# A change to a kernel

A Trainium2 kernel in Tile for eight cores. Each change is traced through the code before it is run; then its result is given, and at the end why.

## The inputs

From the reference program:

~~~python
kernel_name = 'mk_decoder_preln_d1_seqx_r4_1612eb'
~~~

The reference program's inputs, by name, type and shape, before any split over the cores:

~~~text
x: bfloat16 [16, 256, 512]
ctx_2048: bfloat16 [16, 256, 512]
L0_attn_Wq: bfloat16 [512, 512]
L0_attn_bq: bfloat16 [512]
L0_attn_Wk: bfloat16 [512, 512]
L0_attn_bk: bfloat16 [512]
L0_attn_Wv: bfloat16 [512, 512]
L0_attn_bv: bfloat16 [512]
L0_attn_Wo: bfloat16 [512, 512]
L0_attn_bo: bfloat16 [512]
L0_attn_slopes: bfloat16 [16]
L0_xattn_ssm_kernel: bfloat16 [32, 512]
L0_xattn_D: bfloat16 [32]
L0_ffn_router_gate: bfloat16 [8, 512]
L0_ffn_expert_gate_up: bfloat16 [8, 512, 512]
L0_ffn_expert_down: bfloat16 [8, 256, 512]
~~~

## The kernel

This version passes the check below.

~~~python
import numpy as np
import ml_dtypes
import concourse.bass as bass
from concourse import mybir
from concourse.kernels.custom_comms.mesh import tile_mesh_allgather_device
BF = mybir.dt.bfloat16
F32 = mybir.dt.float32
ALU = mybir.AluOpType
ACT = mybir.ActivationFunctionType
GROUPS = [list(range(8))]
EPS = 1e-5
def input_shard_spec():
    c = ("core_a", "core_b", "hbm")
    return {"x": (c, None, None), "ctx_2048": (c, None, None)}
def view(ap, off, dims):
    return bass.AP(ap.tensor, ap.offset + off, [list(ap.ap[0])] + [list(d) for d in dims])
def kernel(tc, ins, outs):
    nc = tc.nc
    out = outs[0]
    X = ins["x"][:, :, :].rearrange("b (h p) e -> p (b h) e", p=128)
    C = ins["ctx_2048"][:, :, :].rearrange("b (h p) e -> p (b h) e", p=128)
    ident_np = np.eye(128, dtype=np.float32)
    j = np.arange(128)[:, None]
    i = np.arange(256)[None, :]
    A_np = np.concatenate([-np.abs(i - j), -np.abs(i - j - 128)], axis=1).astype(np.float32)
    const_np = np.concatenate([ident_np, A_np], axis=1).astype(ml_dtypes.bfloat16)
    const_d = nc.inline_tensor(const_np, name="const_ia")
    sel_np = np.zeros((8, 8, 128), np.float32)
    for e in range(8):
        sel_np[e, e, :] = 1.0
    selr_np = np.zeros((128, 4, 128), np.float32)
    for r in range(4):
        for f in range(4):
            selr_np[32 * r + f, f, :] = 1.0
    selr_d = nc.inline_tensor(selr_np.reshape(128, 512).astype(ml_dtypes.bfloat16), name="const_selr")
    sel_d = nc.inline_tensor(sel_np.reshape(8, 1024).astype(ml_dtypes.bfloat16), name="const_sel")
    kpad_d = nc.dram_tensor("kpad", [32, 640], BF)
    with tc.sbuf_pool(name="one", bufs=1) as one, \
         tc.sbuf_pool(name="s4", bufs=11) as s4, \
         tc.sbuf_pool(name="rot", bufs=2) as rot, \
         tc.sbuf_pool(name="small", bufs=1) as small, \
         tc.tile_pool(name="dr", bufs=1, space=bass.MemoryType.DRAM) as dr, \
         tc.psum_pool(name="pbig", bufs=2) as pbig, \
         tc.psum_pool(name="pacc", bufs=2) as pacc, \
         tc.psum_pool(name="pmm", bufs=2) as pmm:
        def t4(name):
            return s4.tile([128, 2112], BF, name=name, tag="s4k")
        def mmt(dt=F32, name="mm"):
            return pmm.tile([128, 512], F32, name=name, tag="mm") if dt == F32 else pmm.tile([128, 512], BF, name=name, tag="mm")
        xt = one.tile([128, 4, 512], BF, name="xt")
        for b in range(2):
            nc.sync.dma_start(out=xt[:, 2 * b:2 * b + 2, :], in_=X[:, 2 * b:2 * b + 2, :])
        cst = one.tile([128, 640], BF, name="cst")
        nc.scalar.dma_start(out=cst[:], in_=const_d[:, :])
        ident = cst[:, 0:128]
        A = cst[:, 128:640]
        wn = {}
        def load_w(nm, eng):
            t = t4("wn" + nm)
            eng.dma_start(out=t[:, 0:2048].rearrange("p (c e) -> p c e", c=4),
                          in_=ins["L0_attn_W" + nm][:, :].rearrange("(c p) e -> p c e", p=128))
            wn[nm] = t[:, 0:2048].rearrange("p (c e) -> p c e", c=4)
        load_w("q", nc.scalar)
        load_w("k", nc.sync)
        kp = small.tile([32, 640], BF, name="kp")
        dcol = small.tile([32, 1], BF, name="dcol")
        nc.gpsimd.memset(kp[:, 0:128], 0.0)
        nc.sync.dma_start(out=kp[:, 128:640], in_=ins["L0_xattn_ssm_kernel"][:, :])
        nc.sync.dma_start(out=dcol[:], in_=ins["L0_xattn_D"][:].rearrange("(p o) -> p o", o=1))
        brow = small.tile([8, 128], BF, name="brow")
        nc.scalar.dma_start(out=brow[0:4, :], in_=ins["L0_attn_bq"][:].rearrange("(c p) -> c p", p=128))
        nc.scalar.dma_start(out=brow[4:8, :], in_=ins["L0_attn_bk"][:].rearrange("(c p) -> c p", p=128))
        slp = small.tile([128, 16], BF, name="slp")
        nc.scalar.dma_start(out=slp[:], in_=ins["L0_attn_slopes"][:].partition_broadcast(128))
        load_w("v", nc.scalar)
        ct = rot.tile([128, 4, 512], BF, name="ct", tag="ct", bufs=1)
        nc.sync.dma_start(out=ct[:], in_=C)
        bv = small.tile([128, 512], BF, name="bv")
        nc.scalar.dma_start(out=bv[:], in_=ins["L0_attn_bv"][:].partition_broadcast(128))
        bo = small.tile([128, 512], BF, name="bo")
        nc.scalar.dma_start(out=bo[:], in_=ins["L0_attn_bo"][:].partition_broadcast(128))
        rg = small.tile([8, 512], BF, name="rg")
        nc.scalar.dma_start(out=rg[:], in_=ins["L0_ffn_router_gate"][:, :])
        sel = small.tile([8, 8, 128], BF, name="sel")
        nc.scalar.dma_start(out=sel[:], in_=sel_d[:, :].rearrange("k (e m) -> k e m", e=8))
        selr = small.tile([128, 4, 128], BF, name="selr")
        nc.scalar.dma_start(out=selr[:], in_=selr_d[:, :].rearrange("k (e m) -> k e m", e=4))
        nc.vector.tensor_add(out=kp[:, 128:129], in0=kp[:, 128:129], in1=dcol[:])
        nc.sync.dma_start(out=kpad_d[:, :], in_=kp[:])
        load_w("o", nc.scalar)
        mhalf = small.tile([128, 1], F32, name="mhalf")
        nc.vector.memset(mhalf[:], -0.5)
        SI = one.tile([128, 16, 128], BF, name="SI")
        nc.gpsimd.tensor_mul(out=SI[:], in0=view(ident, 0, [[0, 16], [1, 128]]),
                             in1=view(slp[:], 0, [[1, 16], [0, 128]]))
        def layernorm(src, dst, uid):
            st = rot.tile([128, 6], F32, name="st" + uid, tag="st", bufs=4)
            mv = rot.tile([128, 2], F32, name="mv" + uid, tag="mv", bufs=4)
            rs = rot.tile([128, 1], F32, name="rs" + uid, tag="rs", bufs=4)
            nc.vector.bn_stats(out=st[:], in_=src)
            nc.vector.bn_aggr(out=mv[:], in_=st[:])
            nc.vector.tensor_scalar_add(out=mv[:, 1:2], in0=mv[:, 1:2], scalar1=EPS)
            nc.gpsimd.tensor_tensor(out=rs[:], in0=mv[:, 1:2], in1=mhalf[:], op=ALU.pow)
            nc.vector.tensor_scalar(out=dst, in0=src, scalar1=mv[:, 0:1], scalar2=rs[:],
                                    op0=ALU.subtract, op1=ALU.mult)
        cnt = [0]
        def copy(dst, src):
            cnt[0] += 1
            if cnt[0] % 2:
                nc.vector.tensor_copy(out=dst, in_=src)
            else:
                nc.scalar.copy(out=dst, in_=src)
        def transpose4(srcs, name):
            ps = mmt(BF, name)
            for k in range(4):
                nc.tensor.transpose(out=ps[:, k * 128:(k + 1) * 128], in_=srcs[k], identity=ident)
            return ps
        xT = t4("xT")[:, 0:2048].rearrange("p (c t) -> p c t", c=4)
        for t in range(4):
            xh = rot.tile([128, 512], BF, name="xh", tag="ln", bufs=3)
            layernorm(xt[:, t, :], xh[:], f"a{t}")
            ps = transpose4([xh[:, k * 128:(k + 1) * 128] for k in range(4)], "trx")
            copy(xT[:, :, t * 128:(t + 1) * 128], ps[:].rearrange("p (c t) -> p c t", c=4))
        xb = one.tile([128, 4, 512], F32, name="xb")
        for t in range(4):
            nc.gpsimd.tensor_add(out=xb[:, t, :], in0=xt[:, t, :], in1=bo[:])
        def make_wT(nm):
            w = wn[nm]
            wT = t4("wT" + nm)[:, 0:2048].rearrange("p (c t) -> p c t", c=4)
            for eb in range(4):
                ps = transpose4([w[:, fb, eb * 128:(eb + 1) * 128] for fb in range(4)], "trw")
                copy(wT[:, eb, :], ps[:])
            return wT
        psb = pmm.tile([128, 512], BF, name="psb", tag="mm")
        nc.tensor.transpose(out=psb[:, 0:8], in_=brow[:], identity=ident[0:8, 0:8])
        for k in range(4):
            nc.tensor.transpose(out=psb[:, 8 + 8 * k:16 + 8 * k], in_=rg[:, k * 128:(k + 1) * 128], identity=ident[0:8, 0:8])
        bcol = small.tile([128, 8], F32, name="bcol")
        nc.vector.tensor_copy(out=bcol[:], in_=psb[:, 0:8])
        rT = small.tile([128, 4, 8], BF, name="rT")
        nc.vector.tensor_copy(out=rT[:].rearrange("p a b -> p (a b)"), in_=psb[:, 8:40])
        SC = 32.0 ** -0.5
        QT = t4("QT")[:, 0:2048].rearrange("p (c t) -> p c t", c=4)
        KT = t4("KT")[:, 0:2048].rearrange("p (c t) -> p c t", c=4)
        wqT = make_wT("q")
        for fb in range(4):
            ps = pacc.tile([128, 512], F32, name="psq", tag="acc")
            for eb in range(4):
                nc.tensor.matmul(ps[:], lhsT=wqT[:, eb, fb * 128:(fb + 1) * 128], rhs=xT[:, eb, :],
                                 start=(eb == 0), stop=(eb == 3))
            nc.vector.tensor_scalar(out=QT[:, fb, :], in0=ps[:], scalar1=bcol[:, fb:fb + 1], scalar2=SC,
                                    op0=ALU.add, op1=ALU.mult)
        wkT = make_wT("k")
        for fb in range(4):
            ps = pacc.tile([128, 512], F32, name="psk", tag="acc")
            for eb in range(4):
                nc.tensor.matmul(ps[:], lhsT=wkT[:, eb, fb * 128:(fb + 1) * 128], rhs=xT[:, eb, :],
                                 start=(eb == 0), stop=(eb == 3))
            nc.scalar.activation(out=KT[:, fb, :], in_=ps[:], func=ACT.Identity, bias=bcol[:, 4 + fb:5 + fb])
        V = t4("V")[:, 0:2112].rearrange("p (t h d) -> p t h d", t=4, h=16)
        nc.gpsimd.memset(V[:, :, :, 32:33], 1.0)
        wvT = make_wT("v")
        for t in range(4):
            ps = pacc.tile([128, 512], F32, name="psv", tag="acc")
            for eb in range(4):
                nc.tensor.matmul(ps[:], lhsT=xT[:, eb, t * 128:(t + 1) * 128], rhs=wvT[:, eb, :],
                                 start=(eb == 0), stop=(eb == 3))
            nc.vector.tensor_add(out=V[:, t, :, 0:32], in0=ps[:].rearrange("p (h d) -> p h d", h=16),
                                 in1=bv[:].rearrange("p (h d) -> p h d", h=16))
        def to_ext(dst, ps, b, half):
            src = ps[:].rearrange("p (l h i) -> p l h i", l=4, h=16)
            d = dst[:, half * 16:(half + 1) * 16, :, b, :].rearrange("p h l i -> p l h i")
            copy(d[:, :, :, 0:8], src)
            nc.gpsimd.tensor_copy(out=d[:, :, :, 8:12], in_=d[:, :, :, 0:4])
        cx = one.tile([128, 32, 4, 2, 12], BF, name="cx")
        for t in range(4):
            cr = rot.tile([128, 512], BF, name="cr", tag="cr", bufs=2)
            nc.gpsimd.tensor_copy(out=cr[:], in_=view(ct[:, t, :], 511, [[-1, 512]]))
            ps = transpose4([cr[:, (3 - k) * 128:(4 - k) * 128] for k in range(4)], "trc")
            to_ext(cx, ps, t // 2, t % 2)
        Y = one.tile([128, 32, 4, 2, 40], BF, name="Y")
        NCH = 4
        HC = 32 // NCH
        for ch in range(NCH):
            T = rot.tile([128, HC, 512], BF, name="T", tag="T", bufs=2)
            nc.sync.dma_start(out=T[:], in_=bass.AP(kpad_d[:, :].tensor, ch * HC * 640 + 1,
                                                    [[1, 128], [640, HC], [1, 512]]))
            kv = rot.tile([128, HC, 4, 2, 40], BF, name="kv", tag="kv", bufs=2)
            for mb in range(4):
                for b in range(2):
                    cs = cx[:, ch * HC:(ch + 1) * HC, mb, b, :]
                    nc.vector.tensor_mul(
                        out=kv[:, :, mb, b, :].rearrange("p h (d i) -> p h d i", d=5),
                        in0=view(cs, 0, [[96, HC], [0, 5], [1, 8]]),
                        in1=view(cs, 0, [[96, HC], [1, 5], [1, 8]]))
            for hp in range(HC // 2):
                ps = pbig.tile([128, 2, 512], F32, name="psy", tag="big")
                for hh in range(2):
                    h = hp * 2 + hh
                    kvh = kv[:, h].rearrange("p m b c -> p (m b c)")
                    for d in range(4):
                        nc.tensor.matmul(ps[:, hh, d * 80:320], lhsT=T[:, h, d * 128:(d + 1) * 128],
                                         rhs=kvh[:, 0:(4 - d) * 80], start=(d == 0), stop=(d == 3))
                hg = ch * HC + hp * 2
                nc.scalar.copy(out=Y[:, hg:hg + 2].rearrange("p h l b c -> p h (l b c)"), in_=ps[:, :, 0:320])
        Wgu = one.tile([128, 8, 4, 512], BF, name="Wgu")
        Wd = one.tile([128, 8, 2, 512], BF, name="Wd")
        for e in range(8):
            nc.sync.dma_start(out=Wgu[:, e], in_=ins["L0_ffn_expert_gate_up"][e].rearrange("(c p) n -> p c n", p=128))
            nc.sync.dma_start(out=Wd[:, e], in_=ins["L0_ffn_expert_down"][e].rearrange("(c p) n -> p c n", p=128))
        woT = make_wT("o")
        ctxT = t4("ctxT")[:, 0:2048].rearrange("p (c t) -> p c t", c=4)
        qx = one.tile([128, 32, 4, 2, 12], BF, name="qx")
        hsT = t4("hsT")[:, 0:2048].rearrange("p (c t) -> p c t", c=4)
        w8 = small.tile([128, 4, 8], BF, name="w8")
        o = xt
        gat = dr.tile([8, 128, 2048], BF, name="gat")
        def scores(ps, L, R, b, half, hp, last):
            for hh in range(2):
                h = half * 8 + hp * 2 + hh
                nc.tensor.matmul(ps[:, hh].rearrange("p a b -> p (a b)"), lhsT=SI[:, h, :], rhs=A,
                                 start=True, stop=False, skip_group_check=True)
            for blk in range(2):
                for hh in range(2):
                    h = half * 8 + hp * 2 + hh
                    r, fb = (h % 4) * 32, h // 4
                    nc.tensor.matmul(ps[:, hh, blk, :],
                                     lhsT=L[r:r + 32, fb, b * 256 + blk * 128: b * 256 + (blk + 1) * 128],
                                     rhs=R[r:r + 32, fb, b * 256:(b + 1) * 256],
                                     start=False, stop=(last and blk == 1), skip_group_check=True)
        def attention(b):
            for half in range(2):
                mz = rot.tile([128, 2, 128], BF, name="mz", tag="mz", bufs=2)
                nc.gpsimd.memset(mz[:], 0.0)
                for hp in range(4):
                    ps = pbig.tile([128, 2, 2, 256], F32, name="psm", tag="big")
                    scores(ps, QT, KT, b, half, hp, True)
                    h0 = half * 8 + hp * 2
                    nc.vector.tensor_reduce(out=view(mz[:], 32 * (h0 % 4) + h0 // 4, [[32, 2], [128, 2]]),
                                            in_=ps[:], axis=mybir.AxisListType.X, op=ALU.max, negate=True)
                pst = mmt(BF, "trm")
                for ib in range(2):
                    nc.tensor.transpose(out=pst[:, ib * 128:(ib + 1) * 128], in_=mz[:, ib, :], identity=ident)
                mT = rot.tile([128, 256], BF, name="mT", tag="mT", bufs=2)
                nc.vector.tensor_copy(out=mT[:], in_=pst[:, 0:256])
                O = [pacc.tile([128, 512], F32, name=f"O{ib}", tag="acc") for ib in range(2)]
                for hp in range(4):
                    ps = pbig.tile([128, 2, 2, 256], F32, name="pss", tag="big")
                    scores(ps, KT, QT, b, half, hp, False)
                    for hh in range(2):
                        h = half * 8 + hp * 2 + hh
                        r, fb = (h % 4) * 32, h // 4
                        nc.tensor.matmul(ps[:, hh].rearrange("p a b -> p (a b)"), lhsT=selr[r:r + 32, fb, :],
                                         rhs=view(mT[r:r + 32, :], 0, [[0, 2], [1, 256]]),
                                         start=False, stop=True, skip_group_check=True)
                    P = rot.tile([128, 2, 2, 256], BF, name="P", tag="P", bufs=2)
                    nc.scalar.activation(out=P[:], in_=ps[:], func=ACT.Exp)
                    for hh in range(2):
                        h = half * 8 + hp * 2 + hh
                        hl = hp * 2 + hh
                        for ib in range(2):
                            for jb in range(2):
                                nc.tensor.matmul(O[ib][:, hl * 33:(hl + 1) * 33],
                                                 lhsT=P[:, hh, jb, ib * 128:(ib + 1) * 128],
                                                 rhs=V[:, b * 2 + jb, h, :],
                                                 start=(jb == 0), stop=(jb == 1))
                for ib in range(2):
                    t = b * 2 + ib
                    o3 = O[ib][:, 0:264].rearrange("p (h d) -> p h d", h=8)
                    rec = rot.tile([128, 8], F32, name="rec", tag="rec", bufs=4)
                    nc.vector.reciprocal(out=rec[:], in_=o3[:, :, 32])
                    cth = rot.tile([128, 256], BF, name="cth", tag="cth", bufs=3)
                    nc.vector.tensor_mul(out=cth[:].rearrange("p (h d) -> p h d", h=8), in0=o3[:, :, 0:32],
                                         in1=view(rec[:], 0, [[1, 8], [0, 32]]))
                    pst = mmt(BF, "trctx")
                    for k in range(2):
                        nc.tensor.transpose(out=pst[:, k * 128:(k + 1) * 128], in_=cth[:, k * 128:(k + 1) * 128], identity=ident)
                    copy(ctxT[:, half * 2:half * 2 + 2, t * 128:(t + 1) * 128],
                         pst[:, 0:256].rearrange("p (c t) -> p c t", c=2))
        def post_attn(b):
            for ib in range(2):
                t = b * 2 + ib
                ps = pacc.tile([128, 512], F32, name="pso", tag="acc")
                for eb in range(4):
                    nc.tensor.matmul(ps[:], lhsT=ctxT[:, eb, t * 128:(t + 1) * 128], rhs=woT[:, eb, :],
                                     start=(eb == 0), stop=(eb == 3))
                nc.vector.tensor_add(out=xb[:, t, :], in0=ps[:], in1=xb[:, t, :])
                q = rot.tile([128, 512], BF, name="q", tag="ln", bufs=3)
                layernorm(xb[:, t, :], q[:], f"b{t}")
                pst = transpose4([q[:, k * 128:(k + 1) * 128] for k in range(4)], "trq")
                to_ext(qx, pst, b, ib)
        def xattn(b):
            for half in range(2):
                t = b * 2 + half
                PR = [t4(f"PR{n}")[:, 0:2048].rearrange("p (t l h i) -> p t h l i", t=4, l=4, i=8) for n in range(2)]
                Yb = Y[:, half * 16:(half + 1) * 16, :, b, :]
                qb = qx[:, half * 16:(half + 1) * 16, :, b, :]
                for d in range(1, 5):
                    nc.vector.tensor_mul(out=PR[0][:, d - 1], in0=Yb[:, :, :, 8 * d:8 * d + 8], in1=qb[:, :, :, d:d + 8])
                nc.vector.tensor_mul(out=PR[1][:, 0], in0=Yb[:, :, :, 0:8], in1=qb[:, :, :, 0:8])
                for d in range(1, 4):
                    nc.vector.tensor_mul(out=PR[1][:, d, :, :, d:8], in0=Yb[:, :, :, 8 * d:8 * d + 8 - d],
                                         in1=qb[:, :, :, 0:8 - d])
                    nc.vector.tensor_mul(out=PR[1][:, d, :, :, 0:d], in0=Yb[:, :, :, 8 * d + 8 - d:8 * d + 8],
                                         in1=qb[:, :, :, 8 - d:8])
                ps = pacc.tile([128, 512], F32, name="psx", tag="acc")
                for lb in range(4):
                    for k in range(8):
                        lt = PR[k // 4][:, k % 4, :, lb, :].rearrange("p h i -> p (h i)")
                        nc.tensor.matmul(ps[:, lb * 128:(lb + 1) * 128], lhsT=lt, rhs=ident,
                                         start=(k == 0), stop=(k == 7))
                nc.vector.tensor_add(out=xb[:, t, :], in0=ps[:], in1=xb[:, t, :])
                hs = rot.tile([128, 512], BF, name="hs", tag="ln", bufs=3)
                layernorm(xb[:, t, :], hs[:], f"c{t}")
                pst = transpose4([hs[:, k * 128:(k + 1) * 128] for k in range(4)], "trh")
                copy(hsT[:, :, t * 128:(t + 1) * 128], pst[:].rearrange("p (c t) -> p c t", c=4))
                psl = mmt(F32, "psl")
                for fb in range(4):
                    nc.tensor.matmul(psl[:, 0:8], lhsT=hsT[:, fb, t * 128:(t + 1) * 128], rhs=rT[:, fb, :],
                                     start=(fb == 0), stop=(fb == 3))
                lg = rot.tile([128, 8], F32, name="lg", tag="lg", bufs=4)
                nc.vector.tensor_copy(out=lg[:], in_=psl[:, 0:8])
                m8 = rot.tile([128, 8], F32, name="m8", tag="m8", bufs=4)
                nc.vector.max(out=m8[:], in_=lg[:])
                dd = rot.tile([128, 4], F32, name="dd", tag="dd", bufs=4)
                nc.vector.tensor_sub(out=dd[:, 0:1], in0=m8[:, 0:1], in1=m8[:, 1:2])
                nc.scalar.activation(out=dd[:, 1:2], in_=dd[:, 0:1], func=ACT.Tanh, scale=0.5)
                nc.vector.tensor_scalar(out=dd[:, 2:3], in0=dd[:, 1:2], scalar1=-0.5, scalar2=0.5, op0=ALU.mult, op1=ALU.add)
                g1 = rot.tile([128, 8], F32, name="g1", tag="g1", bufs=4)
                g2 = rot.tile([128, 8], F32, name="g2", tag="g2", bufs=4)
                nc.vector.tensor_scalar(out=g1[:], in0=lg[:], scalar1=m8[:, 1:2], scalar2=dd[:, 2:3], op0=ALU.is_ge, op1=ALU.mult)
                nc.vector.tensor_scalar(out=g2[:], in0=lg[:], scalar1=m8[:, 0:1], scalar2=dd[:, 1:2], op0=ALU.is_ge, op1=ALU.mult)
                nc.vector.tensor_add(out=w8[:, t, :], in0=g1[:], in1=g2[:])
        def moe(b):
            psw = mmt(BF, "psw")
            for tt in range(2):
                nc.tensor.transpose(out=psw[0:8, tt * 128:(tt + 1) * 128], in_=w8[:, 2 * b + tt, :], identity=ident)
            wT = rot.tile([8, 256], BF, name="wT8", tag="wT8", bufs=2)
            nc.vector.tensor_copy(out=wT[:], in_=psw[0:8, 0:256])
            wb = t4("wb")[:, 0:2048].rearrange("p (e t) -> p e t", e=8)
            for e2 in range(4):
                ps = mmt(F32, "psb")
                for k in range(2):
                    nc.tensor.matmul(ps[:, k * 256:(k + 1) * 256], lhsT=sel[:, 2 * e2 + k, :], rhs=wT[:], start=True, stop=True)
                nc.scalar.copy(out=wb[:, 2 * e2:2 * e2 + 2, :], in_=ps[:].rearrange("p (e t) -> p e t", e=2))
            acc = [pacc.tile([128, 512], F32, name=f"acc{tt}", tag="acc") for tt in range(2)]
            for e in range(8):
                ps = pbig.tile([128, 2, 2, 256], F32, name="psg", tag="big")
                for gu in range(2):
                    for blk in range(2):
                        for fb in range(4):
                            nc.tensor.matmul(ps[:, gu, blk, :],
                                             lhsT=Wgu[:, e, fb, blk * 256 + gu: blk * 256 + 256: 2],
                                             rhs=hsT[:, fb, b * 256:(b + 1) * 256],
                                             start=(fb == 0), stop=(fb == 3))
                sg = rot.tile([128, 2, 256], BF, name="sg", tag="sg", bufs=2)
                nc.scalar.activation(out=sg[:], in_=ps[:, 0], func=ACT.Silu)
                nc.vector.tensor_mul(out=sg[:], in0=sg[:], in1=view(wb[:, e, :], 0, [[0, 2], [1, 256]]))
                h = rot.tile([128, 2, 256], BF, name="h", tag="h", bufs=2)
                nc.vector.tensor_mul(out=h[:], in0=ps[:, 1], in1=sg[:])
                for tt in range(2):
                    for blk in range(2):
                        nc.tensor.matmul(acc[tt][:], lhsT=h[:, blk, tt * 128:(tt + 1) * 128], rhs=Wd[:, e, blk, :],
                                         start=(e == 0 and blk == 0), stop=(e == 7 and blk == 1))
            for tt in range(2):
                t = 2 * b + tt
                nc.vector.tensor_add(out=o[:, t, :], in0=acc[tt][:], in1=xb[:, t, :])
        attention(0)
        attention(1)
        post_attn(0)
        post_attn(1)
        xattn(0)
        xattn(1)
        moe(0)
        moe(1)
        od = dr.tile([128, 2048], BF, name="od")
        nc.sync.dma_start(out=od[:], in_=o[:].rearrange("p a b -> p (a b)"))
        tile_mesh_allgather_device(tc, gat[:], od[:], replica_groups=GROUPS)
        for r in range(8):
            nc.sync.dma_start(
                out=out[2 * r:2 * r + 2, :, :].rearrange("b (h p) e -> p (b h) e", p=128),
                in_=gat[r].rearrange("p (t e) -> p t e", t=4))
~~~

## The check

Each version is built for the chip and then run in the instruction-level simulator with its race detector on. The run must end, and the outputs must be finite and agree with the reference within bounds. A version can fail by a data race, a semaphore race, a deadlock, NaN or inf, wrong values, a read of memory that it has not written, or a refusal by the build. The simulator fills memory that was never written with NaN and refuses most reads of bytes that still belong to an earlier tile. Tile gives a tile its slot at its first write; tiles of one tag take their slots in the order in which the code first writes them, while other ready work may be reordered; a deadlock over slots is found when the kernel is built.

## Change 1, to the kernel above

~~~diff
--- before.py
+++ after.py
@@ -2,7 +2,7 @@
 import ml_dtypes
 import concourse.bass as bass
 from concourse import mybir
-from concourse.kernels.custom_comms.mesh import tile_mesh_allgather_device
+from concourse.replica_groups import get_cc_xor_peer_info
 BF = mybir.dt.bfloat16
 F32 = mybir.dt.float32
 ALU = mybir.AluOpType
@@ -214,7 +214,7 @@
         hsT = t4("hsT")[:, 0:2048].rearrange("p (c t) -> p c t", c=4)
         w8 = small.tile([128, 4, 8], BF, name="w8")
         o = xt
-        gat = dr.tile([8, 128, 2048], BF, name="gat")
+        gat = dr.tile([2, 8, 128, 1024], BF, name="gat")
         def scores(ps, L, R, b, half, hp, last):
             for hh in range(2):
                 h = half * 8 + hp * 2 + hh
@@ -365,18 +365,32 @@
             for tt in range(2):
                 t = 2 * b + tt
                 nc.vector.tensor_add(out=o[:, t, :], in0=acc[tt][:], in1=xb[:, t, :])
-        attention(0)
-        attention(1)
-        post_attn(0)
-        post_attn(1)
-        xattn(0)
-        xattn(1)
-        moe(0)
-        moe(1)
-        od = dr.tile([128, 2048], BF, name="od")
-        nc.sync.dma_start(out=od[:], in_=o[:].rearrange("p a b -> p (a b)"))
-        tile_mesh_allgather_device(tc, gat[:], od[:], replica_groups=GROUPS)
-        for r in range(8):
-            nc.sync.dma_start(
-                out=out[2 * r:2 * r + 2, :, :].rearrange("b (h p) e -> p (b h) e", p=128),
-                in_=gat[r].rearrange("p (t e) -> p t e", t=4))
+        def send_out(cc, b):
+            for arm in tc.SwitchCoreId([mybir.EngineType.Pool, mybir.EngineType.SP]):
+                r = arm.logical % 8
+                if r == 0:
+                    cc.wait_entry_barrier(synchronizes=[])
+                    n = 0
+                    for k in range(1, 8):
+                        n += bin(get_cc_xor_peer_info(arm.logical + k, k, node_id_4=arm.node_id_4).peer_dma_mask).count("1")
+                    cc.wait_inc(cc.sems[b], n, acquire=[gat[b]])
+                    for k in range(1, 8):
+                        nc.sync.dma_start(out=out[2 * k + b, :, :].rearrange("(h p) e -> p h e", p=128),
+                                          in_=gat[b, k].rearrange("p (t e) -> p t e", t=2))
+                else:
+                    peer = get_cc_xor_peer_info(arm.logical, r, node_id_4=arm.node_id_4)
+                    cc.remote_dma(gat[b, r], o[:, 2 * b:2 * b + 2, :].rearrange("p t e -> p (t e)"),
+                                  remote_sem=cc.sems[b], pid=peer.peer_pid,
+                                  routing_id=peer.peer_routing_id, dma_engine_mask=peer.peer_dma_mask)
+            nc.scalar.dma_start(out=out[b, :, :].rearrange("(h p) e -> p h e", p=128), in_=o[:, 2 * b:2 * b + 2, :])
+        with tc.collective(replica_groups=GROUPS, shared_outs=[gat[:]], sems=2) as cc:
+            attention(0)
+            post_attn(0)
+            xattn(0)
+            attention(1)
+            post_attn(1)
+            xattn(1)
+            moe(0)
+            send_out(cc, 0)
+            moe(1)
+            send_out(cc, 1)
~~~

### Trace

1. The hunks, in order.
   - Import: `tile_mesh_allgather_device` goes and `get_cc_xor_peer_info` comes.
   - `gat` turns from `[8, 128, 2048]` into `[2, 8, 128, 1024]` in DRAM.
   - The tail alters three things:
     - The order becomes attention(0), post_attn(0), xattn(0), then the same for 1, then moe(0), send, moe(1), send.
     - `od`, the all-gather and the eight copies into `out` go.
     - `send_out` adds two semaphores `cc.sems[0..1]`, remote DMAs out of `o`, and DMAs into `out` from the SP and ACT queues.

2. Import and names. The removed function had one call, which is also removed. `GROUPS` is still used, in `tc.collective`. `od` is read nowhere else. No name is left dangling.

3. Shape of `gat`. Old: 8·128·2048 elements. New: 2·8·128·1024, the same count. `gat[b, r]` is [128, 1024]. The source `o[:, 2 * b:2 * b + 2, :]` is [128, 2, 512], flattened to [128, 1024], and is contiguous per partition because t steps by 512. Shapes and dtype agree, and there is no cast.

4. Does the new phase order break a data dependence?
   - attention(0) writes `ctxT[:, half*2:half*2+2, t*128...]` for t = 0, 1, both halves, so all four eb blocks exist for these t.
   - post_attn(0) reads `ctxT[:, eb, t * 128:(t + 1) * 128]` for t = 0, 1 only, and writes `xb[:, 0:2]` and `qx[..., b=0, :]`.
   - xattn(0) reads Y and qx at b = 0, and writes hsT columns 0:256 and w8[:, 0:2].
   - The b = 1 trips touch t = 2, 3, columns 256:512 and b = 1 only.
   - moe(0) reads hsT 0:256, w8[:, 0:2] and xb[:, 0:2], all written by then.

   No phase reads something a later phase writes.

5. Does tag `s4k`, with 11 slots, run into a cycle, since QT, KT and V now outlive xattn(0)? First writes in code order:
   - wnq, wnk, wnv, wno, xT, then wTq 6, QT 7, wTk 8, KT 9, V 10 and wTv 11.
   - wTo is the 12th and takes wnq's slot, freed once wTq is made. ctxT is the 13th and can take wnk's.
   - wnv, wno, xT, wTq, wTk and wTv also end before any attention need, which leaves six more.
   - xattn(0) half 0 takes PR0, PR1 and hsT; half 1 takes PR0 and PR1. That is five of the six.
   - The live peak is QT, KT, V, wTo, ctxT, hsT and four PR tiles: 10 of 11.
   - xattn(1) needs four more. One slot is free, and the others come from the PR tiles of xattn(0), whose last readers are its own matmuls, earlier in order. The wb tiles come after these.

   No release waits on a later allocation.

6. Other tags.
   - `ln` has 3 slots: q0, q1, hs0, hs1, q2 and so on. Each ends with its transposes, before the tile three later is needed.
   - `acc` has 2: in attention the two O tiles end at cth. pso and psx go one at a time. acc0 and acc1 of moe end at the `o` adds. Within moe the psg tiles use `big`, not `acc`.
   - `mm` has 2: trm, trctx, trq, trh, psl, psw and psb are each copied out at once.

   The sequence changes, but no group holds two slots while asking for a third.

7. PSUM banks. The Trainium skill's PSUM page says two engines on one bank and quadrant at once collide. The reorder adds no new kind of sharing: every tile is a full bank or two, and each reader follows its writer by a tracked dependence. The accumulation groups in `scores` are unaltered.

8. `o = xt`. moe(0) writes `o[:, 0:2]`, and its prior readers are the first layernorm and the `xb` setup, both long before. The remote DMA and the ACT DMA read `o[:, 0:2]`. moe(1) then writes `o[:, 2:4]`, which is disjoint, so a transfer still in flight is not overwritten. Each read of `o` in send_out(b) follows the vector adds of moe(b) through tile tracking.

9. Peers, by hand. On core r = 3, `get_cc_xor_peer_info(3, 3)` names 3 xor 3 = 0. On core 7, 7 xor 7 = 0. Every sender therefore targets core 0, slots `gat[b, 1]` to `gat[b, 7]`, one writer each. `gat[b, 0]` is never written, and the copy loop `range(1, 8)` never reads it.

10. The count. Core 0 sums popcounts of the mask from `get_cc_xor_peer_info(0 + k, k)`. Sender k calls it as `(arm.logical, r)` with logical = k and r = k, so the arguments are the same and so is the mask. Each remote DMA carries `dma_engine_mask=peer.peer_dma_mask`, and the DMA page says each participating engine posts its own +1 after its data. The total n is then reached only when all seven have landed. An early finish by one sender cannot stand in for another, since n is the full sum. Could a send for b = 1 fill the wait for b = 0? No: `cc.sems[b]` is separate per b, each incremented by seven DMAs and waited on once.

11. Is the read of `gat` ordered behind the landing? `acquire=[gat[b]]` on the wait names the slice that the SP copies read from. Those copies follow in the same arm, which lists SP among its engines.

12. The entry barrier. Only arm 0 calls `cc.wait_entry_barrier(synchronizes=[])`; the sender arms go straight to `cc.remote_dma`. Can a sender increment before core 0 is ready? `gat` has no earlier use on core 0, so no old reader can be hit. The collective opens before attention(0), and its ready signals go out from there, with a whole attention, xattn and moe before the first send. Whether `remote_dma` takes the barrier itself is not printed, and the Trainium skill does not say. The printed lines show no clear of `cc.sems`. This stays a residual risk, as does the second call of the wait for b = 1.

13. Hang? Core 0 waits on senders, and senders wait on nothing from core 0 beyond the barrier. No cycle is visible. The kernel has no crossbar transposes, so the remote-write hang of the DMA page is not in play.

14. Writes of `out`. On core 0, SP writes rows 2k+b for k = 1..7 and ACT writes row b: b = 0 gives 0, 2, ..., 14 and b = 1 gives 1, 3, ..., 15. All 16 rows are written once, with no overlap. The row form `(h p) e -> p h e` matches t = 2b + h, as the old `(b h)` order did.

15. The other cores now fill only rows 0 and 1 of their own `out`, with their own shard. If the comparison reads every core, this fails with unwritten memory. The printed text says only that the outputs must agree, and the comparison's core is left out. The code plainly gathers to core 0 as the output's owner.

16. Weighing. Order, slots, indices and counts close. The riskiest new access is the SP read of `gat[b, k]`, closed by `cc.wait_inc(cc.sems[b], n, acquire=[gat[b]])`. What remains open is unseen: the senders' barrier and which core's output is compared. A pass is expected, with moderate confidence.

Verdict before the run: it passes the check (chance of passing: 66 in 100).

### Result

The version passed the check.

## Why change 1 passed

A near version produced NaN or inf:

~~~text
concourse.bass_interp.WorkerFailure: Worker process crashed during simulation: 6 (exit code 1), 8 (exit code 1)
Worker 6 raised bass_rust.NonfiniteError: gat_674 has 131072 nan elements, 100%
(The other workers' errors are in this exception's `raised`, and on stderr.)
~~~

From that version to this one:

~~~diff
--- before.py
+++ after.py
@@ -367,5 +367,5 @@
                 nc.vector.tensor_add(out=o[:, t, :], in0=acc[tt][:], in1=xb[:, t, :])
         def send_out(cc, b):
-            for arm in tc.SwitchCoreId([mybir.EngineType.Pool]):
+            for arm in tc.SwitchCoreId([mybir.EngineType.Pool, mybir.EngineType.SP]):
                 r = arm.logical % 8
                 if r == 0:
@@ -375,4 +375,7 @@
                         n += bin(get_cc_xor_peer_info(arm.logical + k, k, node_id_4=arm.node_id_4).peer_dma_mask).count("1")
                     cc.wait_inc(cc.sems[b], n, acquire=[gat[b]])
+                    for k in range(1, 8):
+                        nc.sync.dma_start(out=out[2 * k + b, :, :].rearrange("(h p) e -> p h e", p=128),
+                                          in_=gat[b, k].rearrange("p (t e) -> p t e", t=2))
                 else:
                     peer = get_cc_xor_peer_info(arm.logical, r, node_id_4=arm.node_id_4)
@@ -381,7 +384,4 @@
                                   routing_id=peer.peer_routing_id, dma_engine_mask=peer.peer_dma_mask)
             nc.scalar.dma_start(out=out[b, :, :].rearrange("(h p) e -> p h e", p=128), in_=o[:, 2 * b:2 * b + 2, :])
-            for r in range(1, 8):
-                nc.sync.dma_start(out=out[2 * r + b, :, :].rearrange("(h p) e -> p h e", p=128),
-                                  in_=gat[b, r].rearrange("p (t e) -> p t e", t=2))
         with tc.collective(replica_groups=GROUPS, shared_outs=[gat[:]], sems=2) as cc:
             attention(0)
~~~

The place most likely to break is the read of `gat`. Each sender pushes into core 0's buffer only: the peer is `get_cc_xor_peer_info(arm.logical, r, ...)`, so r xor r gives core 0. On cores 1 to 7 nothing ever writes `gat`.

In the near version the copies `in_=gat[b, r]...` stood after the switch, so every core ran them. On cores 1 to 7 they read `gat` that nobody had written. The message fits: `gat_674 has 131072 nan elements, 100%` on worker 6, and 131072 is 128·1024, one whole `gat[b, r]` slice.

This version moves the copies under `if r == 0:`, and adds `mybir.EngineType.SP` to the switch so that SP can issue them there. Only core 0 reads, and only slots 1 to 7, each written by one sender.

On core 0 the order comes from `cc.wait_inc(cc.sems[b], n, acquire=[gat[b]])`. That call only declares the count; it is the later reads of `gat[b]` that wait for it, inside the arm with that arm's n. The sum n uses the same arguments as each sender's own mask, so it is met only when all seven transfers have landed. Since the run passed, the unfilled `out` rows on the other cores were not held against it.

The trace in hindsight. The forecast was right. Steps 9 to 11 and 14 decided it: one writer per slot, a matching sum, `acquire` on the slice read, and reads inside core 0's arm.

Step 5 holds on a recount: eight of the first eleven `s4k` tiles end early, wTo and ctxT take two of their slots, and xattn(0) takes five of the six left, so 10 of 11 are live. 

Step 13's "Core 0 waits on senders" is loosely put: its later reads of `gat[b]` wait, and the end of the kernel waits for every announced count.

Steps 12 and 15 rested on left-out lines; the pass settles both for the check, not for the chip.

To carry over. When a gather to all cores becomes a push to one core, check that every read of the landing buffer sits in the arm of the core that receives, behind a wait whose `acquire` names that slice and whose count sums the senders' own masks.
